# A change to a kernel

A Trainium2 kernel in raw Bass. Each change is traced through the code before it is run; then its result is given, and at the end why.

## The inputs

From the reference program:

~~~python
kernel_name = 'mk_cond_seq_d2_seqx_r8_2f1e09'
~~~

The reference program's inputs, by name, type and shape:

~~~text
x: float32 [16, 128, 128]
cond_1024: float32 [16, 128]
mask_BxS_bf0: bool [16, 128]
mask_BxSxSx11_ik0: int32 [16, 128, 128, 11]
L0_cond_w_adaln1: float32 [256, 128]
L0_cond_b_adaln1: float32 [256]
L0_cond_w_adaln2: float32 [256, 128]
L0_cond_b_adaln2: float32 [256]
L0_cond_wq: float32 [128, 128]
L0_cond_bq: float32 [128]
L0_cond_wk: float32 [128, 128]
L0_cond_bk: float32 [128]
L0_cond_wv: float32 [128, 128]
L0_cond_bv: float32 [128]
L0_cond_wo: float32 [128, 128]
L0_cond_bo: float32 [128]
L0_cond_w1: float32 [512, 128]
L0_cond_b1: float32 [512]
L0_cond_w2: float32 [128, 512]
L0_cond_b2: float32 [128]
L1_cond_W_self: float32 [128, 256]
L1_cond_b_self: float32 [128]
L1_cond_w_bias: float32 [11]
L1_cond_b_bias: float32 []
L1_cond_Wq: float32 [2, 128, 128]
L1_cond_bq: float32 [2, 128]
L1_cond_Wk: float32 [2, 128, 128]
L1_cond_bk: float32 [2, 128]
L1_cond_Wout: float32 [2, 16, 8, 128]
L1_cond_bout: float32 [2, 128]
~~~

## The kernel

This version passes the check below. Parts that the changes do not touch are left out, as marked.

~~~python
from contextlib import ExitStack
import numpy as np
import concourse.bass as bass
from concourse import mybir
ALU = mybir.AluOpType
ACT = mybir.ActivationFunctionType
AX = mybir.AxisListType
F32 = mybir.dt.float32
BF16 = mybir.dt.bfloat16
I32 = mybir.dt.int32
U8 = mybir.dt.uint8
P = 128
B = 16
NH = 16
HD = 8
MC = 4
GB = 4
NG = B // GB
GT = GB * P
M = 20
L = 11
HC = 6
CHUNK_HEAD = (0, 6, 10)
CHUNK_NEW = (0, 0, 2)
ROWS = HC * M
QK_SCALE = float(1.0 / np.sqrt(HD))
EPS = 1e-5
NEG = -9000000000000000.0
MASKED = -1e30
# ... lines 30 to 36 left out
W_NAMES = (("wq", P), ("wk", P), ("wv", P), ("wa1", 2 * P), ("cond", B), ("wa2", 2 * P), ("ws", 2 * P),
           ("wo", P), ("w1", MC * P), ("w2", MC * P), ("gq", 2 * P), ("gk", 2 * P), ("gout", 6 * HC * HD))
# ... lines 39 to 45 left out
V_NAMES = (("bq", 1), ("bk", 1), ("bv", 1), ("bo", 0), ("ba1", 2), ("ba2", 2), ("bself", 1), ("b1", MC),
           ("b2", 1), ("gbq", 2), ("gbk", 2), ("gbout", 2))
# ... lines 48 to 52 left out
V_COLS = _n
def build(nc, x, wall, vecs, bo_row, edge_w, mask_cols, mask_row, adj, out):
    with ExitStack() as ctx:
        def sb(name, shape, dt=F32):
            return ctx.enter_context(nc.sbuf_tensor(name, shape, dt))
        def sem(name):
            return ctx.enter_context(nc.semaphore(name))
        psum = ctx.enter_context(nc.psum_tensor("psum", [P, 8, 512], F32))
        w = sb("w", [P, W_COLS])
        vec = sb("vec", [P, V_COLS])
        bo_all = sb("bo_all", [P, P])
        edge_all = sb("edge_all", [P, L + 1])
        mask_c = sb("mask_c", [P, B], U8)
        mask_r = sb("mask_r", [1, B * P], U8)
        mask_neg = sb("mask_neg", [1, B * P], BF16)
        keep = sb("keep", [P, B])
# ... lines 69 to 71 left out
        head_mask = sb("head_mask", [P, NH])
        chunk_mask = sb("chunk_mask", [ROWS, HC * HD])
        batch_mask = sb("batch_mask", [B, B * P])
        ones_bf = batch_mask[0:3, 0:NH * P // 2].bitcast(BF16)
# ... lines 76 to 82 stand in the diff
        v_mem = sb("v_mem", [P, B * NH * (HD + 1)])
        v_aug = v_mem[:].rearrange("p (b h d) -> p b h d", b=B, h=NH)
        parts = sb("parts", [P, 3, 2, B * P], BF16)
        attn_all = sb("attn_all", [P, B, P])
        sfT_all = v_mem[:, 0:B * P]
# ... lines 88 to 92 left out
        norm_mem = sb("norm_mem", [P, 2 * GT])
        split_mem = sb("split_mem", [P, 4 * GT])
        xn = norm_mem[:, 0:GT].rearrange("p (b d) -> p b d", b=GB)
        nT = norm_mem[:, GT:2 * GT]
        qk32 = split_mem[:, 0:2 * GT].rearrange("p (s t) -> p s t", s=2)
        rest = split_mem[:, 2 * GT:4 * GT].rearrange("p (s t) -> p s t", s=2)
        SIDE = 2 * NH * GT
# ... lines 100 to 110 left out
        v_fixed = sb("v_fixed", [P, GB, NH, HD + 1])
        o_rows = norm_mem[:].rearrange("p (j t) -> p j t", j=2)
        den_inv = sb("den_inv", [P, NH])
        attn_g, x_bo, x1, xn2 = (split_mem[:, n * GT:(n + 1) * GT].rearrange("p (b d) -> p b d", b=GB)
                                 for n in range(4))
        attnT = norm_mem[:, 0:GT]
        n2T = norm_mem[:, GT:2 * GT]
        x1T_all = late_mem[:, 0:B * P]
        feat_all = late_mem[:, B * P:3 * B * P].rearrange("p (a t) -> p a t", a=2)
        hT = probs_mem[:].rearrange("p (c t) -> p c t", c=MC)
        nonzero = sb("nonzero", [B, GT])
        adj_int = sb("adj_int", [P, B * M * L], I32)
        adj_f = sb("adj_f", [P, B * M * L])
        edge_bias = sb("edge_bias", [P, 2, B * M])
        edge_sum = sb("edge_sum", [P, 2, B * M])
        edge_keep = sb("edge_keep", [P, 2, B * M])
        HM = NH * M
# ... lines 128 to 136 left out
        gkT = graph_mem[:, at + GB * 2 * P:at + GB * 2 * (P + M)].rearrange("p (b d m) -> p b d m", b=GB, d=2)
        key_feat = split_mem[:, 0:GB * HC * M].rearrange("p (b h m) -> p b h m", b=GB, h=HC)
        aff_max = sb("aff_max", [P, 2, 2, NH])
        gwT = probs_mem[0:ROWS, 0:6 * P]
        v_blocks = sb("v_blocks", [ROWS, 2, 6, HC, HD + 1])
        gden_inv = sb("gden_inv", [P, 2 * NH])
        gout_d = probs_mem[:, 6 * P:10 * P].rearrange("p (b d f) -> p b d f", b=2, d=2)
# ... lines 144 to 150 stand in the diff
            keep_col split_hi split_r split_mid split_done
            s_ready max_done neg_zeroed neg_hi neg_r neg_mid neg_done neg_turned neg_copied st_ready exp_done pv_done
            o_zeroed o_copied o_turned den_done norm_done
            attn_g_ready attn_turned attnT_ready wo_ready x_bo_ready x1_ready ln2_stats ln2_mv ln2_eps ln2_rstd
            xn2_ready x1_turned xn2_turned x1T_ready n2T_ready h_ready gelu_ready y_ready x2T_ready rowsum_ready
            nonzero_ready sf_ready sfT_done
            adj_loaded adj_cast edge_prod edge_bias_done edge_sum_done edge_keep_done edge_neg_done edge_mb_done
            gq_ready gk_ready gqT_done kblk_done aff_ready aff_masked aff_biased aff_maxed aff_centred gw_ready
            gw_turned gwT_done feat_copied key_feat_copied vb_ready vblk_done gpv_ready fT_ready gden_done
            gnorm_done gsum_done gpre_done y_done""".split()
        s = {n: sem(n) for n in names}
        negmax_in = [sem(f"negmax_in{j}") for j in range(GB)]
        out_done = [sem(f"out_done{j}") for j in range(GB)]
        def W(name, n=P, at=0):
            return w[:, W_AT[name] + at:W_AT[name] + at + n]
        def V(name, n=1, at=0):
            return vec[:, V_AT[name] + at:V_AT[name] + at + n]
        def bank(k):
            return psum[:, k, :]
        def group(t, g):
            return t[:, bass.ts(g, GT)]
        def known(b):
            return isinstance(b, int)
        def reuse(eng, semaphore, value, b, first):
            if not known(b) or b >= first:
                eng.wait_ge(semaphore, value)
# ... lines 177 to 185 stand in the diff
                sp.dma_start(t[row:row + n].rearrange("r (a t) -> r a t", t=NH * P),
                             ones_bf[0:n].unsqueeze(1).to_broadcast([n, SIDE // (NH * P), NH * P])).then_inc(
                                 s["stack_ones_in"], 16)
            sp.wait_ge(s["mask_neg_made"], 1)
            def stack(g, turn):
                reuse(sp, s["stack_in"], 16 * N_STACK * g, g, 1)
                sp.wait_ge(s["split_done"], g + 1)
                reuse(sp, s["st_ready"], 4 * GB * (g - 1), g, 2)
                for buf, side, which in ((q_stack, 0, Q_PARTS), (k_stack, 1, K_PARTS)):
                    for n, part in enumerate(which):
                        sp.dma_start(buf[n * HD:(n + 1) * HD, turn].rearrange("r h j t -> r h (j t)"),
                                     parts[:, part, side, bass.ts(g, GT)]).then_inc(s["stack_in"], 16)
                sp.dma_start(k_stack[ROW_MASK:ROW_MASK + 1, turn].rearrange("r h j t -> r h (j t)"),
                             group(mask_neg, g).unsqueeze(1).to_broadcast([1, NH, GT])).then_inc(
# ... lines 200 to 202 left out
            with sp.Fori(1, NG // 2) as pair:
                stack(2 * pair, 0)
                stack(2 * pair + 1, 1)
            with sp.Fori(0, NG) as g:
                for j in range(GB):
                    b = GB * g + j
                    sp.wait_ge(s["y_done"], b + 1)
                    sp.dma_start(out[bass.ds(b, 1)].rearrange("b t d -> t b d"), y_all[:, bass.ds(b, 1), :]).then_inc(out_done[j], 16)
            for j in range(GB):
# ... lines 212 to 232 stand in the diff
            nc.gpsimd.memset(head_mask[:], 1.0).then_inc(s["head_mask_a"], 1)
            nc.gpsimd.memset(chunk_mask[:], 1.0).then_inc(s["chunk_mask_a"], 1)
            pool.wait_ge(s["stack_ones_in"], 16 * 2)
            nc.gpsimd.memset(batch_mask[:], 1.0).then_inc(s["batch_mask_a"], 1)
            nc.gpsimd.memset(ones_col[:], 1.0).then_inc(s["masks_made"], 1)
            def band(t, sem_a, width, pattern):
                pool.wait_ge(sem_a, 1)
                lo = [[-width * n if n else 0, c] for n, c in pattern]
                nc.gpsimd.affine_select(out=t, in_=t, compare_op=ALU.is_ge, fill=0.0, base=0,
                                        pattern=lo, channel_multiplier=1).then_inc(sem_a, 1)
                pool.wait_ge(sem_a, 2)
                hi = [[width * n if n else 0, c] for n, c in pattern]
                nc.gpsimd.affine_select(out=t, in_=t, compare_op=ALU.is_ge, fill=0.0, base=width - 1,
                                        pattern=hi, channel_multiplier=-1).then_inc(s["masks_made"], 1)
            band(head_mask[:], s["head_mask_a"], HD, [[1, NH]])
            band(chunk_mask[:].rearrange("p (h d) -> p h d", h=HC), s["chunk_mask_a"], M, [[1, HC], [0, HD]])
            band(batch_mask[:].rearrange("p (b t) -> p b t", b=B), s["batch_mask_a"], 1, [[1, B], [0, P]])
            pool.wait_ge(s["masks_made"], 5)
            for j in range(2):
                nc.gpsimd.tensor_copy(
# ... lines 253 to 281 stand in the diff
                mb = edge_bias[:, :, bass.ds(b * M, M)]
                for d in range(2):
                    nc.gpsimd.tensor_tensor(
                        aff_b[:, j % 2, d, :].rearrange("p (h m) -> p h m", h=NH), aff[:, j % 2, d, :].rearrange("p (h m) -> p h m", h=NH),
                        mb[:, d, :].unsqueeze(1).to_broadcast([P, NH, M]), ALU.add).then_inc(s["aff_biased"], 1)
            def centre(b, j):
                pool.wait_ge(s["aff_maxed"], b + 1)
                reuse(pool, s["gw_ready"], b - 1, b, 2)
                nc.gpsimd.tensor_tensor(
                    aff_c[:, j % 2].rearrange("p d (h m) -> p (d h) m", h=NH), aff_b[:, j % 2].rearrange("p d (h m) -> p (d h) m", h=NH),
                    aff_max[:, j % 2].rearrange("p d h -> p (d h)").unsqueeze(2).to_broadcast([P, 2 * NH, M]),
                    ALU.subtract).then_inc(s["aff_centred"], 1)
            def sum_directions(b, j):
                pool.wait_ge(s["gnorm_done"], b + 1)
                reuse(pool, s["gpre_done"], b - 1, b, 2)
                nc.gpsimd.tensor_tensor(gout_sum[:, j % 2], gout_d[:, j % 2, 0], gout_d[:, j % 2, 1], ALU.add).then_inc(s["gsum_done"], 1)
            def pool_step(g, j, n=None):
                b = GB * g + j
                if not known(g) or 1 <= b <= B:
                    add_bias(b - 1, (j - 1) % GB)
                if not known(g) or 4 <= b < B + 4:
                    sum_directions(b - 4, j)
                if not known(g) or 1 <= b <= B:
                    centre(b - 1, (j - 1) % GB)
            pool.wait_ge(s["edge_mb_done"], 1)
            for j in range(2 * GB):
                pool_step(j // GB, j % GB)
            with pool.Fori(2, NG) as g:
                for j in range(GB):
                    pool_step(g, j)
            for j in range(GB):
# ... lines 313 to 325 stand in the diff
                    nc.scalar.activation(nT[:, bass.ts(j, P)], psum[:, 0, bass.ts(j, P)], ACT.Identity,
                                         scale=ada[:, 0, bass.ds(g * GB + j, 1)],
                                         bias=ada[:, 1, bass.ds(g * GB + j, 1)]).then_inc(s["nT_ready"], 1)
                act.wait_ge(s["q_ready"], g + 1)
                reuse(act, s["split_r"], g, g, 1)
# ... lines 331 to 336 stand in the diff
            def fix_values(b, j):
                reuse(act, s["pv_done"], 4 * (b - GB) + 4, b, GB)
                act.wait_ge(s["v_done"], B)
                act.wait_ge(s["keep_col"], 1)
                nc.scalar.copy(v_fixed[:, j], v_aug[:, bass.ds(b, 1)].rearrange("p b h d -> p (b h) d")).then_inc(
# ... lines 342 to 347 left out
            def copy_negmax(g, j):
                b = GB * g + j
                act.wait_ge(s["neg_turned"], b + 1)
                if not known(g) or b >= 2:
# ... lines 352 to 354 left out
                act.dma_start(q_stack[ROW_NEGMAX:ROW_NEGMAX + 3, bass.ds(g & 1, 1), :, j, :].rearrange("r g h t -> r (g h) t"), neg_rows[:, j % 2, :]).then_inc(negmax_in[j], 16)
# ... lines 356 to 359 left out
            def act_step(g, j):
                b = GB * g + j
                if not known(g) or 2 <= b < B + 2:
                    exp(b - 2, 0)
                    exp(b - 2, 1)
                if not known(g) or 3 <= b < B + 3:
                    copy_values(b - 3, (j - 3) % GB)
                if not known(g) or 1 <= b <= B:
                    fix_values(b - 1, (j - 1) % GB)
                    copy_negmax(g - (j == 0), (j - 1) % GB)
                if not known(g) or 2 <= b < B + 2:
# ... lines 371 to 373 left out
                act_step(0, j)
            with act.Fori(1, NG) as g:
                for j in range(GB):
# ... lines 377 to 386 stand in the diff
                for j in range(GB):
                    nc.scalar.activation(n2T[:, bass.ts(j, P)], psum[:, 3, bass.ts(j, P)], ACT.Identity,
                                         scale=ada[:, 2, bass.ds(g * GB + j, 1)],
                                         bias=ada[:, 3, bass.ds(g * GB + j, 1)]).then_inc(s["n2T_ready"], 1)
            def gelu(g, c):
                act.wait_ge(s["h_ready"], MC * g + c + 1)
# ... lines 393 to 404 stand in the diff
                self_features(g)
            for c in range(MC):
                gelu(NG - 1, c)
            self_features(NG - 1)
            def queries_and_keys(b, j):
                act.wait_ge(s["gq_ready"], b + 1)
                reuse(act, s["aff_ready"], b - GB + 1, b, GB)
                for d in range(2):
                    nc.scalar.activation(gqT[:, j, d, :], bank(0)[:, d * P:(d + 1) * P], ACT.Identity, scale=QK_SCALE,
                                         bias=gbq_scaled[:, d:d + 1]).then_inc(s["gqT_done"], 1)
                for d in range(2):
                    nc.scalar.activation(gkT[:, j, d, :], bank(0)[:, 2 * P + d * M:2 * P + (d + 1) * M], ACT.Identity,
                                         bias=V("gbk", 1, d)).then_inc(s["gqT_done"], 1)
            def copies(b, j):
                reuse(act, s["fT_ready"], b - GB + 1, b, GB)
                nc.scalar.copy(feat[:, j], feat_all[:, :, bass.ts(b, P)]).then_inc(s["feat_copied"], 1)
                reuse(act, s["vb_ready"], b - GB + 1, b, GB)
                nc.scalar.copy(key_feat[:, j], sfT_all[:, bass.ds(b * P, M)].unsqueeze(1).to_broadcast([P, HC, M])
# ... lines 423 to 427 left out
            def graph_weights(b, j):
                act.wait_ge(s["gw_turned"], b + 1)
                reuse(act, s["gpv_ready"], b, b, 1)
                nc.scalar.copy(gwT.rearrange("p (d t) -> p d t", d=2),
                               psum[0:ROWS, 3:5, 0:3 * P]).then_inc(s["gwT_done"], 1)
            def graph_act_step(g, j):
                b = GB * g + j
                if not known(g) or 2 <= b < B + 2:
                    graph_exp(b - 2, (j - 2) % GB)
                if not known(g) or b < B:
# ... lines 438 to 448 stand in the diff
                for j in range(GB):
                    graph_act_step(g, j)
            for j in range(2 * GB):
# ... lines 452 to 464 stand in the diff
                dve.wait_ge(stats_sem, GB * g + GB)
                nc.vector.memset(carrier[:], 0.0)
                for j in range(GB):
                    nc.vector.bn_aggr(mean_var[:, j, :], stats[:, j, :]).then_inc(mv_sem, 1)
                dve.wait_ge(mv_sem, GB * g + GB)
                nc.vector.tensor_scalar(var_eps[:], mean_var[:, :, 1], EPS, None, ALU.add).then_inc(eps_sem, 1)
            def normalise(dst, src, ready_sem):
                for j in range(GB):
                    nc.vector.tensor_scalar(dst[:, j, :], src(j), mean_var[:, j, 0:1], rstd[:, j:j + 1],
                                            ALU.subtract, ALU.mult).then_inc(ready_sem, 1)
# ... lines 475 to 514 stand in the diff
                                        AX.X, ALU.max).then_inc(s["max_done"], 1)
            def split_negmax(b):
                dve.wait_ge(s["max_done"], 4 * b + 4)
                reuse(dve, s["neg_turned"], b, b, 1)
                nc.vector.tensor_scalar(neg_parts[:, 0, :], row_max[:], -1.0, None, ALU.mult).then_inc(s["neg_hi"], 1)
                dve.wait_ge(s["neg_hi"], b + 1)
                nc.vector.scalar_tensor_tensor(neg_rest[:], row_max[:], -1.0, neg_parts[:, 0, :], ALU.mult,
                                               ALU.subtract).then_inc(s["neg_r"], 1)
# ... lines 523 to 525 left out
                nc.vector.tensor_tensor(neg_parts[:, 2, :], neg_rest[:], neg_parts[:, 1, :], ALU.subtract).then_inc(
                    s["neg_done"], 1)
            def attn_normalise(b):
                dve.wait_ge(s["o_turned"], b + 1)
                o = bank(2).rearrange("p (h d) -> p h d", h=NH)
                nc.vector.reciprocal(den_inv[:], o[:, :, HD]).then_inc(s["den_done"], 1)
                dve.wait_ge(s["den_done"], b + 1)
# ... lines 533 to 546 stand in the diff
                    if not known(g) or b < B:
                        quad_max(b, c)
                    if c == 1 and (not known(g) or 4 <= b < B + 4):
                        attn_normalise(b - 4)
                if not known(g) or b < B:
                    split_negmax(b)
            dve.wait_ge(s["nT_ready"], B)
            for k in (0, 3):
                nc.vector.memset(bank(k), 0.0).then_inc(s["o_zeroed"], 1)
# ... lines 556 to 574 stand in the diff
                reuse(dve, s["x1_turned"], g, g, 1)
                nc.vector.tensor_tensor(x1.rearrange("p b d -> p (b d)"), bank(1), x_bo.rearrange("p b d -> p (b d)"),
                                        ALU.add).then_inc(s["x1_ready"], 1)
                dve.wait_ge(s["x1_ready"], g + 1)
# ... lines 579 to 583 left out
                nc.vector.tensor_scalar(group(x1T_all, g), bank(2), V("b2"), None, ALU.add).then_inc(s["x1T_ready"], 1)
            def x2_and_rows(g):
                dve.wait_ge(s["y_ready"], g + 1)
                dve.wait_ge(s["x1T_ready"], g + 1)
                nc.vector.tensor_tensor(feat_all[:, 0, bass.ts(g, GT)], bank(6), group(x1T_all, g), ALU.add).then_inc(
                    s["x2T_ready"], 1)
# ... lines 590 to 605 stand in the diff
            def key_blocks(b, j):
                dve.wait_ge(s["gqT_done"], 4 * b + 4)
                reuse(dve, s["aff_ready"], b - GB + 1, b, GB)
                nc.vector.tensor_tensor(
                    k_blocks[:, j].rearrange("p d (h m) -> p d h m", h=NH),
                    gkT[:, j].unsqueeze(2).to_broadcast([P, 2, NH, M]),
                    head_mask[:].unsqueeze(1).unsqueeze(3).to_broadcast([P, 2, NH, M]), ALU.mult).then_inc(s["kblk_done"], 1)
            def mask_aff(b, j):
                dve.wait_ge(s["aff_ready"], b + 1)
                reuse(dve, s["aff_biased"], 2 * (b - 2) + 2, b, 2)
                nc.vector.tensor_tensor(
                    aff[:, j % 2].rearrange("p d (h m) -> p d h m", h=NH),
                    psum[:, 6:8, 0:NH * M].rearrange("p d (h m) -> p d h m", h=NH),
                    edge_keep[:, :, bass.ds(b * M, M)].unsqueeze(2).to_broadcast([P, 2, NH, M]), ALU.mult
                ).then_inc(s["aff_masked"], 1)
            def max_aff(b, j):
                dve.wait_ge(s["aff_biased"], 2 * b + 2)
                reuse(dve, s["aff_centred"], b - 1, b, 2)
                nc.vector.tensor_reduce(aff_max[:, j % 2].rearrange("p d h -> p (d h)"),
                                        aff_b[:, j % 2].rearrange("p d (h m) -> p (d h) m", h=NH), AX.X, ALU.max).then_inc(s["aff_maxed"], 1)
            def value_blocks(b, j):
                dve.wait_ge(s["vb_ready"], b + 1)
                reuse(dve, s["gpv_ready"], b - 1, b, 2)
                nc.vector.tensor_tensor(
                    v_blocks[:, j % 2, :, :, 0:HD], psum[0:ROWS, 2, 0:6 * HC * HD].rearrange("p (k h d) -> p k h d", k=6, h=HC),
                    chunk_mask[:].rearrange("p (h d) -> p h d", h=HC).unsqueeze(1).to_broadcast([ROWS, 6, HC, HD]), ALU.mult
                ).then_inc(s["vblk_done"], 1)
            def graph_normalise(b, j):
                dve.wait_ge(s["gpv_ready"], b + 1)
                o = bank(5)[:, 0:2 * NH * (HD + 1)].rearrange("p (h d) -> p h d", h=2 * NH)
                nc.vector.reciprocal(gden_inv[:], o[:, :, HD]).then_inc(s["gden_done"], 1)
                dve.wait_ge(s["gden_done"], b + 1)
                reuse(dve, s["gsum_done"], b - 1, b, 2)
                nc.vector.tensor_tensor(gout_d[:, j % 2].rearrange("p d (h e) -> p (d h) e", h=NH), o[:, :, 0:HD],
                                        gden_inv[:].unsqueeze(2).to_broadcast([P, 2 * NH, HD]), ALU.mult).then_inc(
                                            s["gnorm_done"], 1)
            def finish(b, j):
                dve.wait_ge(s["gsum_done"], b + 1)
                dve.wait_ge(s["fT_ready"], b + 1)
                nc.vector.tensor_tensor(g_pre[:], bank(1)[:, P:2 * P], gout_sum[:, j % 2], ALU.add).then_inc(s["gpre_done"], 1)
                dve.wait_ge(s["gpre_done"], b + 1)
                nc.vector.scalar_tensor_tensor(y_all[:, bass.ds(b, 1), :].rearrange("p b d -> p (b d)"), g_pre[:], 0.0, bank(1)[:, 0:P], ALU.max, ALU.add).then_inc(
                    s["y_done"], 1)
            def graph_dve_step(g, j):
                b = GB * g + j
                if not known(g) or 1 <= b <= B:
# ... lines 652 to 663 stand in the diff
            key_blocks(0, 0)
            for j in range(2 * GB):
                graph_dve_step(j // GB, j % GB)
            with dve.Fori(2, NG - 1) as g:
                for j in range(GB):
                    graph_dve_step(g, j)
            for j in range(2 * GB + 1):
                graph_dve_step(NG - 1 + j // GB, j % GB)
        @block.tensor
        def _(pe):
            def mm(dst, lhsT, rhs, start=True, stop=True):
                return nc.tensor.matmul(dst, lhsT, rhs, start=start, stop=stop)
            pe.wait_ge(s["w_loaded"], 16)
            for n in range(4):
                mm(bank(7)[:, n * B:(n + 1) * B], W(("wa1", "wa2")[n // 2], P, n % 2 * P), W("cond", B)).then_inc(s["ada_ready"], 1)
            mm(psum[0:B, 6, 0:P], W("cond", B), W("ws", P, P)).then_inc(s["qvec_ready"], 1)
            pe.wait_ge(s["ident_made"], 2)
            def project_in(g):
# ... lines 682 to 685 left out
                pe.wait_ge(s["nT_ready"], GB * g + GB)
# ... lines 687 to 689 left out
                reuse(pe, s["v_done"], GB * g, g, 1)
                for j in range(GB):
                    t = mm(bank(3)[:, j * P:(j + 1) * P], nT[:, j * P:(j + 1) * P], W("wv"))
                t.then_inc(s["v_ready"], 1)
            project_in(0)
            with pe.Fori(1, NG) as g:
                project_in(g)
            def stacked(t, rows, g, j, h, slot=None):
                return t[0:rows, bass.ds(g % 2 if rows == ROWS_ST else g & 1, 1), h, j, :].rearrange("r g t -> r (g t)")
# ... lines 699 to 752 left out
            pe.wait_ge(s["ident_bf_made"], 1)
# ... lines 754 to 761 left out
            pe.wait_ge(s["wrest_loaded"], 16)
            pe.wait_ge(s["norm_done"], B)
# ... lines 764 to 766 left out
            pe.wait_ge(s["masks_made"], 5 + 2)
            def turn_attn(g):
# ... lines 769 to 772 left out
                t.then_inc(s["attn_turned"], 1)
            def project(g):
                pe.wait_ge(s["attnT_ready"], g + 1)
# ... lines 776 to 778 left out
                t.then_inc(s["wo_ready"], 1)
# ... lines 780 to 797 left out
            def mlp_out(g):
                pe.wait_ge(s["bank6_read"], g + 1)
# ... lines 800 to 803 left out
            def self_features(g):
                pe.wait_ge(s["x2T_ready"], g + 1)
                mm(psum[0:B, 7, :], ones_col[:], feat_all[:, 0, bass.ts(g, GT)]).then_inc(s["rowsum_ready"], 1)
# ... lines 807 to 828 left out
            pe.wait_ge(s["attnT_ready"], NG)
            pe.wait_ge(s["x1_ready"], NG)
            pe.wait_ge(s["x1T_ready"], NG)
            pe.wait_ge(s["n2T_ready"], B)
            pe.wait_ge(s["gelu_ready"], MC * NG)
            pe.wait_ge(s["bank6_read"], NG + 1)
            pe.wait_ge(s["nonzero_ready"], NG)
            def queries_and_keys(b):
                reuse(pe, s["gqT_done"], 4 * b, b, 1)
                for d in range(2):
                    mm(bank(0)[:, d * P:(d + 1) * P], W("gq", P, d * P), sfT_all[:, bass.ts(b, P)])
                for d in range(2):
                    t = mm(bank(0)[:, 2 * P + d * M:2 * P + (d + 1) * M], W("gk", P, d * P), sfT_all[:, bass.ds(b * P, M)])
                t.then_inc(s["gq_ready"], 1)
            def turn_weights(b, j):
                pe.wait_ge(s["gw_ready"], b + 1)
                reuse(pe, s["gwT_done"], b, b, 1)
                for d in range(2):
                    for c in range(3):
                        h = CHUNK_HEAD[c]
                        t = nc.tensor.transpose(psum[0:ROWS, 3 + d, c * P:(c + 1) * P], gw[:, j % 2, d, h * M:h * M + ROWS], ident[:])
                t.then_inc(s["gw_turned"], 1)
            def graph_values(b, j):
                pe.wait_ge(s["gwT_done"], b + 1)
                pe.wait_ge(s["vblk_done"], b + 1)
                reuse(pe, s["gnorm_done"], b, b, 1)
                for d in range(2):
                    for c in range(3):
                        first = CHUNK_NEW[c]
                        at = (d * NH + CHUNK_HEAD[c] + first) * (HD + 1)
                        n = (HC - first) * (HD + 1)
                        t = mm(bank(5)[:, at:at + n], gwT[:, (d * 3 + c) * P:(d * 3 + c + 1) * P],
                               v_blocks[:, j % 2, 3 * d + c, first:, :].rearrange("p h d -> p (h d)"))
                t.then_inc(s["gpv_ready"], 1)
# ... lines 863 to 868 left out
            def affinities(g, j):
# ... lines 870 to 873 left out
                for d in range(2):
                    t = mm(bank(6 + d)[:, 0:NH * M], gqT[:, j, d, :], k_blocks[:, j, d, :])
                t.then_inc(s["aff_ready"], 1)
            def value_projection(b, j):
                pe.wait_ge(s["key_feat_copied"], b + 1)
                reuse(pe, s["vblk_done"], b, b, 1)
                mm(psum[0:ROWS, 2, 0:6 * HC * HD], key_feat[:, j].rearrange("p h m -> p (h m)"),
                   W("gout", 6 * HC * HD)).then_inc(s["vb_ready"], 1)
            def graph_pe_step(g, j):
# ... lines 883 to 900 stand in the diff
                for j in range(GB):
                    graph_pe_step(g, j)
            for j in range(2 * GB):
                graph_pe_step(NG - 1 + j // GB, j % GB)
def kernel(**inputs):
# ... lines 906 to 909 left out
    def dh(v):
        return v.reshape(NH, HD, *v.shape[1:]).swapaxes(0, 1).reshape(v.shape)
    adj = a("mask_BxSxSx11_ik0")
    columns = {
# ... lines 914 to 920 left out
        "gout": np.concatenate([m[h:h + HC].reshape(HC * HD, P).T for m in a("L1_cond_Wout") for h in CHUNK_HEAD], axis=1),
    }
    vectors = {
        "bq": dh(a("L0_cond_bq"))[:, None], "bk": dh(a("L0_cond_bk"))[:, None], "bv": a("L0_cond_bv")[:, None],
        "ba1": a("L0_cond_b_adaln1").reshape(2, P).T, "ba2": a("L0_cond_b_adaln2").reshape(2, P).T,
        "bself": a("L1_cond_b_self")[:, None], "b1": a("L0_cond_b1").reshape(MC, P).T, "b2": a("L0_cond_b2")[:, None],
        "gbq": a("L1_cond_bq").T, "gbk": a("L1_cond_bk").T, "gbout": a("L1_cond_bout").T,
    }
    arrays = {
        "x": a("x"),
        "wall": np.concatenate([columns[n] for n, _ in W_NAMES], axis=1),
        "vecs": np.concatenate([vectors[n] for n, size in V_NAMES if size], axis=1),
        "bo_row": a("L0_cond_bo").reshape(1, P),
        "edge_w": np.concatenate([a("L1_cond_w_bias").reshape(1, L), a("L1_cond_b_bias").reshape(1, 1)], axis=1),
        "mask_cols": np.ascontiguousarray(a("mask_BxS_bf0").T),
        "mask_row": np.ascontiguousarray(a("mask_BxS_bf0").reshape(1, B * P)),
        "adj": np.stack([adj[:, :, :M].transpose(1, 0, 2, 3).reshape(P, B * M * L),
                         adj[:, :M].transpose(2, 0, 1, 3).reshape(P, B * M * L)]),
# ... lines 939 to 948 left out
~~~

## The check

Each version is built for the chip and then run in the instruction-level simulator with its race detector on. The run must end, and the outputs must be finite and agree with the reference within bounds. A version can fail by a data race, a semaphore race, a deadlock, NaN or inf, wrong values, a read of memory that it has not written, or a refusal by the build. The simulator fills memory that was never written with NaN and refuses most reads of bytes that still belong to an earlier tile.

## Change 1, to the kernel above

~~~diff
--- before.py
+++ after.py
@@ -76,7 +76,7 @@
         minus_half = sb("minus_half", [P, GB])
         bq_scaled = sb("bq_scaled", [P, 1])
         gbq_scaled = sb("gbq_scaled", [P, 2])
-        bself_bout = sb("bself_bout", [P, 1])
+        bout_sum = sb("bout_sum", [P, 1])
         ada = sb("ada", [P, 4, B])
         q_vec = sb("q_vec", [B, P])
         x_all = sb("x_all", [P, B, P])
@@ -144,7 +144,7 @@
         gout_sum = split_mem[:, 4 * P:6 * P].rearrange("p (b f) -> p b f", b=2)
         g_pre = sb("g_pre", [P, P])
         y_all = attn_all
-        names = """x_loaded w_loaded wrest_loaded small_loaded ones_made ident_made ident_bf_made masks_made
+        names = """x_first_loaded vec_loaded x_loaded edge_added bout_made feat_ready bq_made w_loaded wrest_loaded small_loaded ones_made ident_made ident_bf_made masks_made
             head_mask_a chunk_mask_a chunk_mask_b batch_mask_a batch_mask_b keep_made mask_neg_made bias_made condT_in ada_ready ada_done qvec_ready bank6_read
             stack_in stack_ones_in v_fixed_in
             ln1_stats ln1_mv ln1_eps ln1_rstd xn_ready xT_ready nT_ready q_ready k_ready v_ready qk_copied v_done
@@ -177,9 +177,10 @@
         block = ctx.enter_context(nc.Block())
         @block.sync
         def _(sp):
-            sp.dma_start(x_all[:, 0:GB, :], x[0:GB].rearrange("b t d -> t b d")).then_inc(s["x_loaded"], 16)
+            sp.dma_start(x_all[:, 0:GB, :], x[0:GB].rearrange("b t d -> t b d")).then_inc(s["x_first_loaded"], 16)
             sp.dma_start(w[:, 0:W_FIRST], wall[:, 0:W_FIRST]).then_inc(s["w_loaded"], 16)
             sp.dma_start(x_all[:, GB:, :], x[GB:].rearrange("b t d -> t b d")).then_inc(s["x_loaded"], 16)
+            sp.dma_start(adj_int[:], adj[0]).then_inc(s["adj_loaded"], 16)
             sp.dma_start(w[:, W_FIRST:], wall[:, W_FIRST:]).then_inc(s["wrest_loaded"], 16)
             sp.wait_ge(s["ones_made"], 1)
             for t, row, n in ((q_all, ROW_MASK, 1), (k_all, ROW_NEGMAX, 3)):
@@ -212,21 +213,30 @@
                 sp.wait_ge(out_done[j], 16 * NG)
         @block.gpsimd
         def _(pool):
-            nc.gpsimd.memset(ones_bf, 1.0).then_inc(s["ones_made"], 1)
+            nc.gpsimd.memset(minus_half[:], -0.5).then_inc(s["masks_made"], 1)
             nc.gpsimd.memset(ident[:], 0.0).then_inc(s["ident_made"], 1)
             pool.wait_ge(s["ident_made"], 1)
             nc.gpsimd.affine_select(out=ident[:], in_=ident[:], compare_op=ALU.not_equal, fill=1.0, base=0,
                                     pattern=[[-1, P]], channel_multiplier=1).then_inc(s["ident_made"], 1)
-            nc.gpsimd.memset(minus_half[:], -0.5).then_inc(s["masks_made"], 1)
             pool.wait_ge(s["ident_made"], 2)
             nc.gpsimd.tensor_copy(ident_bf[:], ident[:]).then_inc(s["ident_bf_made"], 1)
+            nc.gpsimd.memset(ones_bf, 1.0).then_inc(s["ones_made"], 1)
             nc.gpsimd.memset(neg_all[:], 0.0).then_inc(s["neg_zeroed"], 1)
             pool.wait_ge(s["masks_made"], 1)
             def rstd_of(eps_sem, rstd_sem, g):
                 pool.wait_ge(eps_sem, g + 1)
                 nc.gpsimd.tensor_tensor(rstd[:], var_eps[:], minus_half[:], ALU.pow).then_inc(rstd_sem, 1)
-            with pool.Fori(0, NG) as g:
-                rstd_of(s["ln1_eps"], s["ln1_rstd"], g)
+            def split_low(g):
+                mid, lo = (parts[:, n, :, bass.ts(g, GT)] for n in (1, 2))
+                pool.wait_ge(s["split_r"], g + 1)
+                nc.gpsimd.tensor_copy(mid, rest).then_inc(s["split_mid"], 1)
+                pool.wait_ge(s["split_mid"], g + 1)
+                nc.gpsimd.tensor_tensor(lo, rest, mid, ALU.subtract).then_inc(s["split_done"], 1)
+            rstd_of(s["ln1_eps"], s["ln1_rstd"], 0)
+            with pool.Fori(0, NG - 1) as g:
+                rstd_of(s["ln1_eps"], s["ln1_rstd"], g + 1)
+                split_low(g)
+            split_low(NG - 1)
             pool.wait_ge(s["keep_made"], 1)
             nc.gpsimd.tensor_copy(v_aug[:, :, :, HD], keep[:].unsqueeze(2).to_broadcast([P, B, NH])).then_inc(
                 s["keep_col"], 1)
@@ -253,29 +263,51 @@
                     v_blocks[:, j, :, :, HD],
                     chunk_mask[:].rearrange("p (h d) -> p h d", h=HC)[:, :, 0].unsqueeze(1).to_broadcast([ROWS, 6, HC])
                 ).then_inc(s["masks_made"], 1)
+            labels = adj_int[:].rearrange("p (e l) -> p e l", l=L)
+            terms = adj_f[:].rearrange("p (e l) -> p e l", l=L)
+            added = 0
+            def add_labels(out, a, b):
+                nonlocal added
+                if added:
+                    pool.wait_ge(s["edge_added"], added)
+                nc.gpsimd.tensor_tensor(out, a, b, ALU.add).then_inc(s["edge_added"], 1)
+                added += 1
+            def add_tree(first, source, total):
+                add_labels(terms[:, :, 0:5], first[:, :, 0:5], first[:, :, 5:10])
+                add_labels(terms[:, :, 0:2], terms[:, :, 0:2], terms[:, :, 2:4])
+                add_labels(terms[:, :, 0], terms[:, :, 0], terms[:, :, 1])
+                add_labels(terms[:, :, 4], terms[:, :, 4], source[:, :, 10])
+                add_labels(total, terms[:, :, 0], terms[:, :, 4])
             for d in range(2):
                 if d:
-                    pool.wait_ge(s["edge_bias_done"], d)
-                pool.dma_start(adj_int[:], adj[d]).then_inc(s["adj_loaded"], 16)
+                    pool.dma_start(adj_int[:], adj[d]).then_inc(s["adj_loaded"], 16)
                 pool.wait_ge(s["adj_loaded"], 16 * (d + 1))
-                if d:
-                    pool.wait_ge(s["edge_sum_done"], d)
-                nc.gpsimd.tensor_copy(adj_f[:], adj_int[:]).then_inc(s["adj_cast"], 1)
-                pool.wait_ge(s["adj_cast"], d + 1)
-                nc.gpsimd.tensor_tensor(
-                    adj_int[:].bitcast(F32).rearrange("p (e l) -> p e l", l=L), adj_f[:].rearrange("p (e l) -> p e l", l=L),
-                    edge_all[:, 0:L].unsqueeze(1).to_broadcast([P, B * M, L]), ALU.mult).then_inc(s["edge_prod"], 1)
+                nc.gpsimd.tensor_tensor(terms, labels, edge_all[:, 0:L].unsqueeze(1).to_broadcast([P, B * M, L]),
+                                        ALU.mult).then_inc(s["edge_prod"], 1)
+                pool.wait_ge(s["edge_prod"], d + 1)
+                add_tree(terms, terms, edge_bias[:, d, :])
+                add_tree(labels, labels, edge_sum[:, d, :])
+                pool.wait_ge(s["edge_added"], added)
             def fixed_copies(g):
-                pool.wait_ge(s["norm_done"], GB * g + GB)
+                pool.wait_ge(s["norm_done"], B)
                 reuse(pool, s["attn_turned"], g, g, 1)
                 nc.gpsimd.tensor_copy(attn_g, attn_all[:, bass.ts(g, GB), :]).then_inc(s["attn_g_ready"], 1)
                 reuse(pool, s["x1_ready"], g, g, 1)
                 nc.gpsimd.tensor_tensor(x_bo, x_all[:, bass.ts(g, GB), :],
                                         bo_all[:].unsqueeze(1).to_broadcast([P, GB, P]), ALU.add).then_inc(s["x_bo_ready"], 1)
                 rstd_of(s["ln2_eps"], s["ln2_rstd"], g)
+            def add_bout(g):
+                pool.wait_ge(s["bank6_read"], g + 2)
+                nc.gpsimd.tensor_tensor(feat_all[:, 1, bass.ts(g, GT)], group(sfT_all, g), bout_sum[:].to_broadcast([P, GT]),
+                                        ALU.add).then_inc(s["feat_ready"], 1)
+            pool.wait_ge(s["bout_made"], 1)
             fixed_copies(0)
-            with pool.Fori(1, NG) as g:
-                fixed_copies(g)
+            fixed_copies(1)
+            with pool.Fori(0, NG - 2) as g:
+                add_bout(g)
+                fixed_copies(g + 2)
+            add_bout(NG - 2)
+            add_bout(NG - 1)
             def add_bias(b, j):
                 pool.wait_ge(s["aff_masked"], b + 1)
                 reuse(pool, s["aff_maxed"], b - 1, b, 2)
@@ -313,13 +345,16 @@
                 pool_step(NG, j)
         @block.scalar
         def _(act):
-            act.dma_start(vec[:], vecs).then_inc(s["small_loaded"], 16)
+            act.dma_start(vec[:], vecs).then_inc(s["vec_loaded"], 16)
             act.dma_start(mask_c[:], mask_cols).then_inc(s["small_loaded"], 16)
             act.dma_start(mask_r[:], mask_row).then_inc(s["small_loaded"], 16)
             act.dma_start(bo_all[:], bo_row.to_broadcast([P, P])).then_inc(s["small_loaded"], 16)
             act.dma_start(edge_all[:], edge_w.to_broadcast([P, L + 1])).then_inc(s["small_loaded"], 16)
+            act.wait_ge(s["vec_loaded"], 16)
+            nc.scalar.activation(bq_scaled[:], V("bq"), ACT.Copy, scale=QK_SCALE).then_inc(s["bq_made"], 1)
+            act.wait_ge(s["bq_made"], 1)
             act.wait_ge(s["ada_done"], 4)
-            act.wait_ge(s["bias_made"], 3)
+            act.wait_ge(s["keep_made"], 1)
             def project_in(g):
                 act.wait_ge(s["xT_ready"], g + 1)
                 for j in range(GB):
@@ -331,6 +366,13 @@
                 nc.scalar.activation(qk32[:, 0, :], bank(1), ACT.Identity, scale=QK_SCALE, bias=bq_scaled[:]).then_inc(s["qk_copied"], 1)
                 act.wait_ge(s["k_ready"], g + 1)
                 nc.scalar.activation(qk32[:, 1, :], bank(2), ACT.Identity, bias=V("bk")).then_inc(s["qk_copied"], 1)
+                act.wait_ge(s["v_ready"], g + 1)
+                for j in range(GB):
+                    b = g * GB + j
+                    nc.scalar.activation(
+                        v_aug[:, bass.ds(b, 1), :, 0:HD].rearrange("p b h d -> p (b h) d"),
+                        psum[:, 3, bass.ts(j, P)].rearrange("p (h d) -> p h d", h=NH), ACT.Copy,
+                        scale=keep[:, bass.ds(b, 1)]).then_inc(s["v_done"], 1)
             project_in(0)
             with act.Fori(1, NG) as g:
                 project_in(g)
@@ -377,10 +419,6 @@
                     act_step(g, j)
             for j in range(3):
                 act_step(NG, j)
-            def attn_out(g):
-                act.wait_ge(s["attn_turned"], g + 1)
-                reuse(act, s["wo_ready"], g, g, 1)
-                nc.scalar.activation(attnT, bank(0), ACT.Identity, bias=V("bv")).then_inc(s["attnT_ready"], 1)
             def modulate(g):
                 act.wait_ge(s["xn2_turned"], g + 1)
                 reuse(act, s["h_ready"], MC * g, g, 1)
@@ -393,12 +431,9 @@
                 nc.scalar.activation(hT[:, c, :], bank(4 + c % 2), ACT.Gelu, bias=V("b1", 1, c)).then_inc(s["gelu_ready"], 1)
             def self_features(g):
                 act.wait_ge(s["sf_ready"], g + 1)
-                nc.scalar.activation(group(sfT_all, g), bank(6), ACT.Identity, bias=V("bself")).then_inc(s["sfT_done"], 1)
-                nc.scalar.activation(feat_all[:, 1, bass.ts(g, GT)], bank(6), ACT.Identity, bias=bself_bout[:]).then_inc(s["bank6_read"], 1)
-            attn_out(0)
+                nc.scalar.activation(group(sfT_all, g), bank(6), ACT.Identity, bias=V("bself")).then_inc(s["bank6_read"], 1)
             modulate(0)
             with act.Fori(0, NG - 1) as g:
-                attn_out(g + 1)
                 for c in range(MC):
                     gelu(g, c)
                 modulate(g + 1)
@@ -438,11 +473,13 @@
                     copies(b, j)
                 if not known(g) or 2 <= b < B + 2:
                     graph_weights(b - 2, (j - 2) % GB)
-                if not known(g) or b + 2 < B:
-                    queries_and_keys(b + 2, (j + 2) % GB)
+                if not known(g) or b + 3 < B:
+                    queries_and_keys(b + 3, (j + 3) % GB)
             act.wait_ge(s["bank6_read"], NG + 1)
-            queries_and_keys(0, 0)
-            queries_and_keys(1, 1)
+            act.wait_ge(s["bias_made"], 1)
+            for b in range(3):
+                queries_and_keys(b, b)
+            act.wait_ge(s["feat_ready"], NG)
             for j in range(GB):
                 graph_act_step(0, j)
             with act.Fori(1, NG - 1) as g:
@@ -452,13 +489,6 @@
                 graph_act_step(NG - 1 + j // GB, j % GB)
         @block.vector
         def _(dve):
-            dve.wait_ge(s["small_loaded"], 16 * 5)
-            nc.vector.tensor_scalar(keep[:], mask_c[:], -1.0, 1.0, ALU.mult, ALU.add).then_inc(s["keep_made"], 1)
-            nc.vector.tensor_scalar(mask_neg[:], mask_r[:], MASKED, None, ALU.mult).then_inc(s["mask_neg_made"], 1)
-            nc.vector.tensor_scalar(bq_scaled[:], V("bq"), QK_SCALE, None, ALU.mult).then_inc(s["bias_made"], 1)
-            nc.vector.tensor_scalar(gbq_scaled[:], V("gbq", 2), QK_SCALE, None, ALU.mult).then_inc(s["bias_made"], 1)
-            nc.vector.scalar_tensor_tensor(bself_bout[:], V("bself"), V("gbout", 1, 0), V("gbout", 1, 1),
-                                           ALU.add, ALU.add).then_inc(s["bias_made"], 1)
             def layer_stats(src, stats_sem, mv_sem, eps_sem, g):
                 for j in range(GB):
                     nc.vector.bn_stats(stats[:, j, :], src(j)).then_inc(stats_sem, 1)
@@ -475,40 +505,35 @@
             def batch_of_x(g, j):
                 return x_all[:, bass.ds(g * GB + j, 1), :].rearrange("p b d -> p (b d)")
             def ln1(g):
-                dve.wait_ge(s["x_loaded"], 32)
+                dve.wait_ge(*((s["x_loaded"], 16) if not known(g) else (s["x_first_loaded"], 16)))
                 layer_stats(lambda j: batch_of_x(g, j), s["ln1_stats"], s["ln1_mv"], s["ln1_eps"], g)
                 dve.wait_ge(s["ln1_rstd"], g + 1)
                 reuse(dve, s["xT_ready"], g, g, 1)
                 normalise(xn, lambda j: batch_of_x(g, j), s["xn_ready"])
-            def values_and_split(g):
-                dve.wait_ge(s["v_ready"], g + 1)
-                for j in range(GB):
-                    b = g * GB + j
-                    nc.vector.tensor_scalar(
-                        v_aug[:, bass.ds(b, 1), :, 0:HD].rearrange("p b h d -> p (b h) d"),
-                        bank(3)[:, bass.ts(j, P)].rearrange("p (h d) -> p h d", h=NH), keep[:, bass.ds(b, 1)], None, ALU.mult
-                    ).then_inc(s["v_done"], 1)
+            def split_high(g):
                 dve.wait_ge(s["qk_copied"], 2 * g + 2)
                 part = [parts[:, n, :, bass.ts(g, GT)] for n in range(3)]
                 nc.vector.tensor_copy(part[0], qk32).then_inc(s["split_hi"], 1)
                 dve.wait_ge(s["split_hi"], g + 1)
+                reuse(dve, s["split_done"], g, g, 1)
                 nc.vector.tensor_tensor(rest, qk32, part[0], ALU.subtract).then_inc(s["split_r"], 1)
-                dve.wait_ge(s["split_r"], g + 1)
-                nc.vector.tensor_copy(part[1], rest).then_inc(s["split_mid"], 1)
-                dve.wait_ge(s["split_mid"], g + 1)
-                nc.vector.tensor_tensor(part[2], rest, part[1], ALU.subtract).then_inc(s["split_done"], 1)
-            dve.wait_ge(s["keep_made"], 1)
             ln1(0)
+            dve.wait_ge(s["vec_loaded"], 16)
             dve.wait_ge(s["ada_ready"], 4)
             for n, name in enumerate(("ba1", "ba1", "ba2", "ba2")):
                 nc.vector.tensor_scalar(ada[:, n, :], bank(7)[:, n * B:(n + 1) * B], V(name, 1, n % 2), 1.0 - n % 2,
                                         ALU.add, ALU.add).then_inc(s["ada_done"], 1)
             dve.wait_ge(s["qvec_ready"], 1)
             nc.vector.tensor_copy(q_vec[:], psum[0:B, 6, 0:P]).then_inc(s["bank6_read"], 1)
+            dve.wait_ge(s["small_loaded"], 16 * 4)
+            nc.vector.tensor_scalar(keep[:], mask_c[:], -1.0, 1.0, ALU.mult, ALU.add).then_inc(s["keep_made"], 1)
+            nc.vector.tensor_scalar(mask_neg[:], mask_r[:], MASKED, None, ALU.mult).then_inc(s["mask_neg_made"], 1)
+            nc.vector.tensor_scalar(gbq_scaled[:], V("gbq", 2), QK_SCALE, None, ALU.mult).then_inc(s["bias_made"], 1)
+            nc.vector.tensor_scalar(bout_sum[:], V("gbout", 1, 0), V("gbout", 1, 1), None, ALU.add).then_inc(s["bout_made"], 1)
             with dve.Fori(0, NG - 1) as g:
                 ln1(g + 1)
-                values_and_split(g)
-            values_and_split(NG - 1)
+                split_high(g)
+            split_high(NG - 1)
             def quad_max(b, c):
                 dve.wait_ge(s["s_ready"], 4 * b + c + 1)
                 nc.vector.tensor_reduce(row_max[:, 4 * c:4 * c + 4], bank(4 + c % 2).rearrange("p (h k) -> p h k", h=4),
@@ -533,14 +558,6 @@
                 nc.vector.tensor_tensor(attn_all[:, bass.ds(b, 1), :].rearrange("p b (h d) -> p (b h) d", h=NH), o[:, :, 0:HD],
                                         den_inv[:].unsqueeze(2).to_broadcast([P, NH, HD]), ALU.mult).then_inc(
                                             s["norm_done"], 1)
-            def edge_total(d):
-                dve.wait_ge(s["adj_cast"], d + 1)
-                nc.vector.tensor_reduce(edge_sum[:, d, :], adj_f[:].rearrange("p (e l) -> p e l", l=L),
-                                        AX.X, ALU.add).then_inc(s["edge_sum_done"], 1)
-            def edge_weighted(d):
-                dve.wait_ge(s["edge_prod"], d + 1)
-                nc.vector.tensor_reduce(edge_bias[:, d, :], adj_int[:].bitcast(F32).rearrange("p (e l) -> p e l", l=L),
-                                        AX.X, ALU.add).then_inc(s["edge_bias_done"], 1)
             def dve_step(g, j):
                 b = GB * g + j
                 for c in range(4):
@@ -556,19 +573,15 @@
             dve.wait_ge(s["neg_zeroed"], 1)
             for j in range(GB):
                 dve_step(0, j)
-                if j == 1:
-                    edge_total(0)
-                if j == 2:
-                    edge_weighted(0)
             with dve.Fori(1, NG) as g:
                 for j in range(GB):
                     dve_step(g, j)
             for j in range(GB):
-                if j == 0:
-                    edge_total(1)
-                if j == 1:
-                    edge_weighted(1)
                 dve_step(NG, j)
+            def attn_out(g):
+                dve.wait_ge(s["attn_turned"], g + 1)
+                reuse(dve, s["wo_ready"], g, g, 1)
+                nc.vector.tensor_scalar(attnT, bank(0), V("bv"), None, ALU.add).then_inc(s["attnT_ready"], 1)
             def x1_and_norm(g):
                 dve.wait_ge(s["wo_ready"], g + 1)
                 dve.wait_ge(s["x_bo_ready"], g + 1)
@@ -590,16 +603,17 @@
                 dve.wait_ge(s["rowsum_ready"], g + 1)
                 nc.vector.scalar_tensor_tensor(nonzero[:], psum[0:B, 7, :], 0.0, group(batch_mask, g), ALU.not_equal,
                                                ALU.mult).then_inc(s["nonzero_ready"], 1)
+            attn_out(0)
             x1_and_norm(0)
             with dve.Fori(0, NG - 1) as g:
+                attn_out(g + 1)
                 x1_and_norm(g + 1)
                 x2_and_rows(g)
-            dve.wait_ge(s["edge_sum_done"], 2)
+            dve.wait_ge(s["edge_added"], 20)
             nc.vector.tensor_scalar(edge_keep[:], edge_sum[:], 0.0, None, ALU.is_gt).then_inc(s["edge_keep_done"], 1)
             dve.wait_ge(s["edge_keep_done"], 1)
             nc.vector.tensor_scalar(edge_sum[:], edge_keep[:], -NEG, NEG, ALU.mult, ALU.add).then_inc(s["edge_neg_done"], 1)
             dve.wait_ge(s["edge_neg_done"], 1)
-            dve.wait_ge(s["edge_bias_done"], 2)
             nc.vector.scalar_tensor_tensor(edge_bias[:], edge_bias[:], edge_all[:, L:L + 1], edge_sum[:], ALU.add,
                                            ALU.add).then_inc(s["edge_mb_done"], 1)
             x2_and_rows(NG - 1)
@@ -652,12 +666,12 @@
                     mask_aff(b - 1, (j - 1) % GB)
                 if not known(g) or 4 <= b < B + 4:
                     graph_normalise(b - 4, j)
+                if not known(g) or 2 <= b < B + 2:
+                    value_blocks(b - 2, (j - 2) % GB)
                 if not known(g) or b + 1 < B:
                     key_blocks(b + 1, (j + 1) % GB)
                 if not known(g) or 1 <= b <= B:
                     max_aff(b - 1, (j - 1) % GB)
-                if not known(g) or 2 <= b < B + 2:
-                    value_blocks(b - 2, (j - 2) % GB)
                 if not known(g) or 5 <= b < B + 5:
                     finish(b - 5, (j - 5) % GB)
             dve.wait_ge(s["masks_made"], 5 + 2)
@@ -883,18 +897,18 @@
                 b = GB * g + j
                 if not known(g) or b < B:
                     affinities(g, j)
+                if not known(g) or 3 <= b < B + 3:
+                    graph_values(b - 3, (j - 3) % GB)
                 if not known(g) or 1 <= b <= B:
                     value_projection(b - 1, (j - 1) % GB)
-                if not known(g) or 3 <= b < B + 3:
-                    graph_values(b - 3, (j - 3) % GB)
                 if not known(g) or 4 <= b < B + 4:
                     turn_features(b - 4, j)
                 if not known(g) or 2 <= b < B + 2:
                     turn_weights(b - 2, (j - 2) % GB)
-                if not known(g) or b + 2 < B:
-                    queries_and_keys(b + 2)
-            queries_and_keys(0)
-            queries_and_keys(1)
+                if not known(g) or b + 3 < B:
+                    queries_and_keys(b + 3)
+            for b in range(3):
+                queries_and_keys(b)
             for j in range(GB):
                 graph_pe_step(0, j)
             with pe.Fori(1, NG - 1) as g:
~~~

### Trace

1. The hunks, in order.
 - `bself_bout` becomes `bout_sum` [P,1].
 - New semaphores: `x_first_loaded`, `vec_loaded`, `edge_added`, `bout_made`, `feat_ready`, `bq_made`.
 - Sync: the first x load signals `x_first_loaded`; `adj[0]` is loaded into `adj_int` here.
 - Pool setup is reordered; `split_low` moves in from Vector (`parts` 1 and 2).
 - Pool edge work becomes two add trees over `adj_int`/`adj_f`; `add_bout` writes `feat_all[:, 1]`.
 - Scalar: `vec` has its own semaphore, `bq_scaled` is made here, and the `v_aug` evacuation of PSUM bank 3 moves here.
 - Scalar loses `attn_out`; `self_features` writes once; `queries_and_keys` runs three ahead.
 - Vector: setup moves after `ln1(0)`; `values_and_split` becomes `split_high`; the edge reductions go; `attn_out` arrives; `value_blocks` moves earlier.
 - Tensor: `graph_values` moves before `value_projection`; queries run three ahead.

2. Loads. `vec` left `small_loaded`, so four DMAs remain (`mask_c`, `mask_r`, `bo_all`, `edge_all`), which is 64, matching `16 * 4`. Vector waits `vec_loaded` 16 before `V("ba1")`, and Scalar waits it before `V("bq")`. `ln1(0)` has a known g, so it waits `x_first_loaded` 16; `ln1(g + 1)` has a loop value, so it waits `x_loaded` 16, the load of `x[GB:]`. Each semaphore has one DMA. Pool reads `edge_all` and `bo_all` after `keep_made`, which Vector raises after `small_loaded` 64. These close.

3. Pool start. `ones_bf` is set later, but Sync still waits `ones_made`, and the overwrite of `batch_mask` still waits `stack_ones_in`. `masks_made` reaches 5 from `minus_half`, `ones_col` and three bands, as before.

4. Does the split shared between Vector and Pool order `rest`? For g=0 Vector writes `rest` and raises `split_r` to 1; Pool copies mid (`split_mid` 1), then lo (`split_done` 1). For g=1 Vector waits `split_done` 1 before rewriting `rest`. For g=3 it waits 3, and `split_low(2)` supplies it. `qk32` is rewritten by Scalar only after `split_r` reaches g. Pool's `rstd_of(g + 1)` precedes `split_low(g)`, matching Vector's `ln1(g + 1)` before `split_high(g)`, so there is no cycle.

5. Edge trees. For d=0 the product waits `adj_loaded` 16, and the trees make 10 increments with a wait before each later one. The sum is slots 0..4 plus 5..9, then 2..3 folded into 0..1, 1 into 0, and slots 4 and 10 added: all 11 labels. For d=1 the Pool DMA overwrites `adj_int` after `edge_added` 10, when all readers are done. Vector waits 20. Mixed int32 and fp32 inputs are converted to fp32 in the elementwise path; label sums are small.

6. The bank 3 move. `values_and_split` held `dve.wait_ge(s["v_ready"], g + 1)` and the bank 3 reads on Vector; both leave that engine. Scalar now runs `act.wait_ge(s["v_ready"], g + 1)` and four activations from `psum[:, 3, bass.ts(j, P)]`, each raising `v_done`. Tensor's next write of bank 3 waits `v_done` at `GB * g`, so PE against Scalar closes for g=1..3: 4, 8, 12. `keep` is read after `keep_made`.

7. Who else touches bank 3 next? Vector does: `dve.wait_ge(s["nT_ready"], B)` followed by `for k in (0, 3): nc.vector.memset(bank(k), 0.0)`. Question: does anything put this memset after Scalar's last four reads, or even after the last value matmuls? The last waits on Vector before it are, for g=3: `qk_copied` 8, `split_hi` 4, `split_done` 3, then `nT_ready` 16.
 - `qk_copied` 8 is raised by Scalar's key copy of g=3, which stands before the `v_ready` wait and the four bank 3 reads in the same `project_in`.
 - `nT_ready` 16 is raised earlier still, and protects bank 0, whose last reader is that modulation.
 - `split_done` 3 belongs to Pool's group 2, itself fed by `split_r` 3.
 No wait on `v_done` or `v_ready` remains in the printed Vector stream up to the memset; the lines around it are printed without a gap.

8. Could an engine order close it? Scalar and Vector have independent streams, and only a semaphore connects them. In the earlier version Vector read bank 3 itself after `v_ready` 4, which also ordered it behind the PE writes. After the change Scalar's reads for batches 12 to 15 and Vector's 512-column memset of bank 3 are unordered, as is the memset against the group 3 `wv` matmuls. The overlap covers all 128 partitions and the same bytes. The Trainium skill's PSUM page says any two different engines on one bank and quadrant at once raise a collision, and that the hardware does not arbitrate. Vector's two split passes and the bank 0 memset may take long enough in practice, but timing is no ordering. The finding is an unordered access pair.

9. Attention output. `attn_out` on Vector waits `attn_turned` and `wo_ready`, writes `attnT`, and precedes `x1_and_norm(g + 1)`. `add_bout(g)` waits `bank6_read` g+2, which counts the `q_vec` copy plus `self_features(g)`; one increment per group keeps the count at 5 in total. `fixed_copies(g + 1)` was issued before `add_bout(g)`, so x1 of g+1 is not starved.

10. Graph phase. Scalar's queries at step b handle b+3 and need `aff_ready` b, from Tensor step b-1: available. `graph_values(b-3)` needs `vblk_done` b-2, produced in Vector step b-1, and `gnorm_done` b-3, produced in Vector step b after `mask_aff(b-1)`, which needs affinities already issued. `value_projection(b-1)` needs `vblk_done` b-1 from Vector step b, whose earlier waits are met by Tensor step b-1. No cycle shows.

11. Weighing. Copy with a per-partition scale is a pointer operand that the activation instruction accepts. No deadlock or miscount was found. The unordered bank 3 pair exists on every schedule, because no semaphore chain leads from Scalar's `v_done` reads to Vector's memset. The race detector should meet it at the end of the projection phase, before any wrong value reaches an output. The forecast is a data race on PSUM bank 3.

Verdict before the run: it fails with a data race (chance of passing: 6 in 100).

### Result

The version was refused by the build.

~~~text
AssertionError: tensor_tensor on nc.gpsimd: mult with in0 dt.int32, in1 dt.float32 and out dt.float32 has no Pool-engine datapath: with a floating-point out the Pool engine runs only pow, or add, subtract and mult on floating-point inputs (neuron-cc: NCC_IBIR766 "the Pool engine only supports pow/add/subtract/mult for float TensorTensor", or NCC_IXCG966 / NCC_IXCG083 when in0 is a 32- or 64-bit integer); use nc.vector.tensor_tensor
  line 960, in kernel: build(nc, *args, out)
  line 214, in build: @block.gpsimd
  line 285, in _: nc.gpsimd.tensor_tensor(terms, labels, edge_all[:, 0:L].unsqueeze(1).to_broadcast([P, B * M, L]),
~~~

## Trying a fix

The build refuses `ALU.mult` on Pool with `in0` int32, `in1` and `out` fp32: for mult and add, a floating-point output does not go with an int32 `in0`. The change dropped `tensor_copy(adj_f[:], adj_int[:])` and feeds `labels`, the int32 view of `adj_int`, straight to the product. Step 5 wrongly allowed that mix. The same slip stands in `add_tree(labels, labels, ...)`: its first add has two int32 inputs. This repair supplies fp32 labels and keeps products apart: cast into `adj_f`, put products into `adj_int` viewed as F32, fold each in place. Both trees stay on Pool. Hidden behind the refusal is step 7's unordered bank 3 memset; a `v_done` wait of 16 on Vector is added for it.

~~~diff
--- before.py
+++ after.py
@@ -264,5 +264,5 @@
                     chunk_mask[:].rearrange("p (h d) -> p h d", h=HC)[:, :, 0].unsqueeze(1).to_broadcast([ROWS, 6, HC])
                 ).then_inc(s["masks_made"], 1)
-            labels = adj_int[:].rearrange("p (e l) -> p e l", l=L)
+            products = adj_int[:].bitcast(F32).rearrange("p (e l) -> p e l", l=L)
             terms = adj_f[:].rearrange("p (e l) -> p e l", l=L)
             added = 0
@@ -273,19 +273,21 @@
                 nc.gpsimd.tensor_tensor(out, a, b, ALU.add).then_inc(s["edge_added"], 1)
                 added += 1
-            def add_tree(first, source, total):
-                add_labels(terms[:, :, 0:5], first[:, :, 0:5], first[:, :, 5:10])
-                add_labels(terms[:, :, 0:2], terms[:, :, 0:2], terms[:, :, 2:4])
-                add_labels(terms[:, :, 0], terms[:, :, 0], terms[:, :, 1])
-                add_labels(terms[:, :, 4], terms[:, :, 4], source[:, :, 10])
-                add_labels(total, terms[:, :, 0], terms[:, :, 4])
+            def add_tree(t, total):
+                add_labels(t[:, :, 0:5], t[:, :, 0:5], t[:, :, 5:10])
+                add_labels(t[:, :, 0:2], t[:, :, 0:2], t[:, :, 2:4])
+                add_labels(t[:, :, 0], t[:, :, 0], t[:, :, 1])
+                add_labels(t[:, :, 4], t[:, :, 4], t[:, :, 10])
+                add_labels(total, t[:, :, 0], t[:, :, 4])
             for d in range(2):
                 if d:
                     pool.dma_start(adj_int[:], adj[d]).then_inc(s["adj_loaded"], 16)
                 pool.wait_ge(s["adj_loaded"], 16 * (d + 1))
-                nc.gpsimd.tensor_tensor(terms, labels, edge_all[:, 0:L].unsqueeze(1).to_broadcast([P, B * M, L]),
+                nc.gpsimd.tensor_copy(adj_f[:], adj_int[:]).then_inc(s["adj_cast"], 1)
+                pool.wait_ge(s["adj_cast"], d + 1)
+                nc.gpsimd.tensor_tensor(products, terms, edge_all[:, 0:L].unsqueeze(1).to_broadcast([P, B * M, L]),
                                         ALU.mult).then_inc(s["edge_prod"], 1)
                 pool.wait_ge(s["edge_prod"], d + 1)
-                add_tree(terms, terms, edge_bias[:, d, :])
-                add_tree(labels, labels, edge_sum[:, d, :])
+                add_tree(products, edge_bias[:, d, :])
+                add_tree(terms, edge_sum[:, d, :])
                 pool.wait_ge(s["edge_added"], added)
             def fixed_copies(g):
@@ -569,4 +571,5 @@
                     split_negmax(b)
             dve.wait_ge(s["nT_ready"], B)
+            dve.wait_ge(s["v_done"], B)
             for k in (0, 3):
                 nc.vector.memset(bank(k), 0.0).then_inc(s["o_zeroed"], 1)
~~~

Every Pool product and add now has fp32 inputs. `adj_cast` orders the cast before products overwrite its source, and the closing `edge_added` wait orders both trees before the next load and cast. The counts stay 10 per direction, 20 in all. The `v_done` wait of 16 orders the bank 3 memset without a cycle, since Scalar's reads do not need it. The remaining risk is another ordering fault in left-out lines that the refusal hid. Chance of passing: 77 in 100.

The patched version stopped with an error in the simulator.

~~~text
RuntimeError: Attempt to update semaphore #187 adj_loaded in software dma but it must start at 0 and instead its value is 16
~~~

### A second try, on top of the first

The datatype refusal is gone: the version built and ran, and a fault it hid now shows. The message says a software DMA may update `adj_loaded`, semaphore #187, only if it starts at 0, and its value is 16. Change 1 moved the `adj[0]` load to `sp.dma_start`, which raises `adj_loaded` to 16; the `adj[1]` load stayed on `pool.dma_start`, whose descriptors are made in software, and still raises the same semaphore. So at d=1 Pool's first update finds 16. The repair gives the Pool DMA a semaphore untouched before. Moving the first load back to its old place on Pool would undo the early load, and moving the second to Sync would put a wait into Sync's stream. `edge_bias_done` has no printed use left, so its name becomes `adj_second_loaded`, and each wait counts one load.

~~~diff
--- before.py
+++ after.py
@@ -155,5 +155,5 @@
             xn2_ready x1_turned xn2_turned x1T_ready n2T_ready h_ready gelu_ready y_ready x2T_ready rowsum_ready
             nonzero_ready sf_ready sfT_done
-            adj_loaded adj_cast edge_prod edge_bias_done edge_sum_done edge_keep_done edge_neg_done edge_mb_done
+            adj_loaded adj_second_loaded adj_cast edge_prod edge_sum_done edge_keep_done edge_neg_done edge_mb_done
             gq_ready gk_ready gqT_done kblk_done aff_ready aff_masked aff_biased aff_maxed aff_centred gw_ready
             gw_turned gwT_done feat_copied key_feat_copied vb_ready vblk_done gpv_ready fT_ready gden_done
@@ -281,6 +281,6 @@
             for d in range(2):
                 if d:
-                    pool.dma_start(adj_int[:], adj[d]).then_inc(s["adj_loaded"], 16)
-                pool.wait_ge(s["adj_loaded"], 16 * (d + 1))
+                    pool.dma_start(adj_int[:], adj[d]).then_inc(s["adj_second_loaded"], 16)
+                pool.wait_ge(s["adj_second_loaded" if d else "adj_loaded"], 16)
                 nc.gpsimd.tensor_copy(adj_f[:], adj_int[:]).then_inc(s["adj_cast"], 1)
                 pool.wait_ge(s["adj_cast"], d + 1)
~~~

Pool's DMA now starts its own semaphore at 0, and Sync's load alone raises `adj_loaded`. Each wait for 16 counts exactly one DMA, and the second load still follows the `edge_added` wait, so `adj_int` has no reader left. The semaphore total does not grow. A left-out use of `edge_bias_done` would fail the build, though none is likely. The attention output and graph phases may not have run yet, so a later fault could still show. Chance of passing: 77 in 100.

The patched version passed the check.

The pass confirms the datatype repair and the separate semaphore together; the patched version was not run on a chip. The patch cures the fault, and the trees and the early load stay. It gives up the cast-free product and any overlap of the bank 3 memset with Scalar's last reads. No run tested that wait alone. The first forecast placed the remaining risk "in left-out lines"; the next fault stood in printed ones.

## Why change 1 failed

Two rules decide the case. The build's message gives the first: with a floating-point output, Pool's add, subtract and mult take floating-point inputs only. The deleted cast into `adj_f` met it. The simulator's message gives the second: a semaphore that a software DMA updates must start at 0, and Sync's load had left `adj_loaded` at 16. The Trainium skill's page "DMA: Bandwidth & Descriptors" likewise asks that a DMA's semaphore be 0 at its first DMA use. Before the change Pool issued both `adj` loads, so its first one found `adj_loaded` at 0.

On a chip. The build refuses this version, so no program exists and nothing reaches a chip.

The trace in hindsight. Step 5 went wrong twice. It noticed "Mixed int32 and fp32 inputs" and closed the point with "are converted to fp32 in the elementwise path", which was assumed for Pool without a check that the engine accepts the combination. The deleted lines were the clue: the earlier code ran `tensor_copy(adj_f[:], adj_int[:])` and waited on `adj_cast` before it multiplied.

It also checked the order of the two `adj` loads and not who raises their semaphore. The order was sound, since Pool issues the second load after its wait on the first. But one load had moved to Sync while the other stayed on Pool, and the simulator refused the shared semaphore. Step 2's "Each semaphore has one DMA" speaks of the semaphores listed there for `vec` and x; `adj_loaded`, which a Sync DMA and a Pool DMA both raise, was never put to that test.

Steps 6 to 8 named a real further gap: no printed Vector wait orders the memset of `bank(3)` after Scalar's `v_done` reads. The patched version adds that wait. No run reached the memset without it, so the race report itself was never seen. Step 11 ranked it first although a refusal by the build precedes any race report.

To carry over. When a change removes a cast before a Pool `tensor_tensor`, write down the dtype of in0, in1 and out for each such instruction: with a float out, the message allows add, subtract and mult only on floating-point inputs. When a load moves to another engine, list which engines' DMAs raise its semaphore, and give Pool's DMA one that starts at 0. Settle operand legality before ordering, since the build refuses before a race can be seen.
